# Rework of the tail of the hand-synchronised DLRM tower: last pair's transposes, spread of the last full unit, and context-layer operands

A Trainium2 kernel in raw Bass, reviewed for correctness before it was run.

## The reference

~~~python
import numpy as np
import jax
import jax.numpy as jnp
def _softmax(x, axis=-1):
    return jax.nn.softmax(x, axis=axis)
def _gelu(x):
    return jax.nn.gelu(x, approximate=True)
def _silu(x):
    return jax.nn.silu(x)
def _sigmoid(x):
    return jax.nn.sigmoid(x)
def _layernorm(x, axis=-1, eps=1e-05):
    m = jnp.mean(x, axis=axis, keepdims=True)
    v = jnp.var(x, axis=axis, keepdims=True)
    return (x - m) / jnp.sqrt(v + eps)
def _scatter_add(tgt, idx, src, axis=0):
    return tgt.at[idx].add(src)
def _segment_sum(src, seg, n):
    return jax.ops.segment_sum(src, seg, n)
kernel_name = 'mk_dlrm_tower_d1_rec_r8_1dcc26'
def setup_inputs(seed: int=0):
    np.random.seed(seed)
    _w = jnp.asarray
    def _rec_inputs():
        import jax
        import jax.numpy as jnp
        _tk = jax.random.key(seed)
        dense_ctx = jax.random.normal(jax.random.fold_in(_tk, 190), (512, 16), jnp.float32)
        ids = jnp.stack([jax.random.randint(jax.random.fold_in(_tk, 200 + f), (512,), 0, v, jnp.int32) for f, v in enumerate([12500, 1250, 12500, 1000, 12500, 1250, 1250, 1250, 1250, 12500, 12500, 1250, 1000, 1000, 1250, 1250, 12500, 12500, 1250, 1000, 12500, 1250, 1250, 1250, 1000, 1250, 1250, 1250, 1000, 1000, 1000, 1250])], axis=1)
        tbl_0 = 0.05 * jax.random.normal(jax.random.fold_in(_tk, 500 + 0), (12500, 256), jnp.float32)
        tbl_1 = 0.05 * jax.random.normal(jax.random.fold_in(_tk, 500 + 1), (1250, 256), jnp.float32)
        tbl_2 = 0.05 * jax.random.normal(jax.random.fold_in(_tk, 500 + 2), (12500, 256), jnp.float32)
        tbl_3 = 0.05 * jax.random.normal(jax.random.fold_in(_tk, 500 + 3), (1000, 256), jnp.float32)
        tbl_4 = 0.05 * jax.random.normal(jax.random.fold_in(_tk, 500 + 4), (12500, 256), jnp.float32)
        tbl_5 = 0.05 * jax.random.normal(jax.random.fold_in(_tk, 500 + 5), (1250, 256), jnp.float32)
        tbl_6 = 0.05 * jax.random.normal(jax.random.fold_in(_tk, 500 + 6), (1250, 256), jnp.float32)
        tbl_7 = 0.05 * jax.random.normal(jax.random.fold_in(_tk, 500 + 7), (1250, 256), jnp.float32)
        tbl_8 = 0.05 * jax.random.normal(jax.random.fold_in(_tk, 500 + 8), (1250, 256), jnp.float32)
        tbl_9 = 0.05 * jax.random.normal(jax.random.fold_in(_tk, 500 + 9), (12500, 256), jnp.float32)
        tbl_10 = 0.05 * jax.random.normal(jax.random.fold_in(_tk, 500 + 10), (12500, 256), jnp.float32)
        tbl_11 = 0.05 * jax.random.normal(jax.random.fold_in(_tk, 500 + 11), (1250, 256), jnp.float32)
        tbl_12 = 0.05 * jax.random.normal(jax.random.fold_in(_tk, 500 + 12), (1000, 256), jnp.float32)
        tbl_13 = 0.05 * jax.random.normal(jax.random.fold_in(_tk, 500 + 13), (1000, 256), jnp.float32)
        tbl_14 = 0.05 * jax.random.normal(jax.random.fold_in(_tk, 500 + 14), (1250, 256), jnp.float32)
        tbl_15 = 0.05 * jax.random.normal(jax.random.fold_in(_tk, 500 + 15), (1250, 256), jnp.float32)
        tbl_16 = 0.05 * jax.random.normal(jax.random.fold_in(_tk, 500 + 16), (12500, 256), jnp.float32)
        tbl_17 = 0.05 * jax.random.normal(jax.random.fold_in(_tk, 500 + 17), (12500, 256), jnp.float32)
        tbl_18 = 0.05 * jax.random.normal(jax.random.fold_in(_tk, 500 + 18), (1250, 256), jnp.float32)
        tbl_19 = 0.05 * jax.random.normal(jax.random.fold_in(_tk, 500 + 19), (1000, 256), jnp.float32)
        tbl_20 = 0.05 * jax.random.normal(jax.random.fold_in(_tk, 500 + 20), (12500, 256), jnp.float32)
        tbl_21 = 0.05 * jax.random.normal(jax.random.fold_in(_tk, 500 + 21), (1250, 256), jnp.float32)
        tbl_22 = 0.05 * jax.random.normal(jax.random.fold_in(_tk, 500 + 22), (1250, 256), jnp.float32)
        tbl_23 = 0.05 * jax.random.normal(jax.random.fold_in(_tk, 500 + 23), (1250, 256), jnp.float32)
        tbl_24 = 0.05 * jax.random.normal(jax.random.fold_in(_tk, 500 + 24), (1000, 256), jnp.float32)
        tbl_25 = 0.05 * jax.random.normal(jax.random.fold_in(_tk, 500 + 25), (1250, 256), jnp.float32)
        tbl_26 = 0.05 * jax.random.normal(jax.random.fold_in(_tk, 500 + 26), (1250, 256), jnp.float32)
        tbl_27 = 0.05 * jax.random.normal(jax.random.fold_in(_tk, 500 + 27), (1250, 256), jnp.float32)
        tbl_28 = 0.05 * jax.random.normal(jax.random.fold_in(_tk, 500 + 28), (1000, 256), jnp.float32)
        tbl_29 = 0.05 * jax.random.normal(jax.random.fold_in(_tk, 500 + 29), (1000, 256), jnp.float32)
        tbl_30 = 0.05 * jax.random.normal(jax.random.fold_in(_tk, 500 + 30), (1000, 256), jnp.float32)
        tbl_31 = 0.05 * jax.random.normal(jax.random.fold_in(_tk, 500 + 31), (1250, 256), jnp.float32)
        _rk = jax.random.fold_in(_tk, 7)
        W_top1 = 0.0441942 * jax.random.normal(jax.random.fold_in(_tk, 801), (512, 512), jnp.float32)
        W_top2 = 0.0441942 * jax.random.normal(jax.random.fold_in(_tk, 802), (512, 256), jnp.float32)
        W_top3 = 0.0625 * jax.random.normal(jax.random.fold_in(_tk, 803), (256, 1), jnp.float32)
        b_top1 = jnp.zeros((512,), jnp.float32)
        b_top2 = jnp.zeros((256,), jnp.float32)
        return (dense_ctx, ids, tbl_0, tbl_1, tbl_2, tbl_3, tbl_4, tbl_5, tbl_6, tbl_7, tbl_8, tbl_9, tbl_10, tbl_11, tbl_12, tbl_13, tbl_14, tbl_15, tbl_16, tbl_17, tbl_18, tbl_19, tbl_20, tbl_21, tbl_22, tbl_23, tbl_24, tbl_25, tbl_26, tbl_27, tbl_28, tbl_29, tbl_30, tbl_31, W_top1, b_top1, W_top2, b_top2, W_top3)
    dense_ctx, ids, tbl_0, tbl_1, tbl_2, tbl_3, tbl_4, tbl_5, tbl_6, tbl_7, tbl_8, tbl_9, tbl_10, tbl_11, tbl_12, tbl_13, tbl_14, tbl_15, tbl_16, tbl_17, tbl_18, tbl_19, tbl_20, tbl_21, tbl_22, tbl_23, tbl_24, tbl_25, tbl_26, tbl_27, tbl_28, tbl_29, tbl_30, tbl_31, W_top1, b_top1, W_top2, b_top2, W_top3 = _rec_inputs()
    def _L0_rec_setup():
        import jax, jax.numpy as jnp
        import numpy as np
        B, N, D = (1024, 32, 256)
        key = jax.random.key(seed)
        x = jax.random.normal(key, (B, N, D), dtype=jnp.float32)
        return {'x': x}
    _L0_rec_all = _L0_rec_setup()
    _L0_rec_in = {k: v for k, v in _L0_rec_all.items() if k in ()}
    del _L0_rec_all
    return {'dense_ctx': dense_ctx, 'ids': ids, 'tbl_0': tbl_0, 'tbl_1': tbl_1, 'tbl_2': tbl_2, 'tbl_3': tbl_3, 'tbl_4': tbl_4, 'tbl_5': tbl_5, 'tbl_6': tbl_6, 'tbl_7': tbl_7, 'tbl_8': tbl_8, 'tbl_9': tbl_9, 'tbl_10': tbl_10, 'tbl_11': tbl_11, 'tbl_12': tbl_12, 'tbl_13': tbl_13, 'tbl_14': tbl_14, 'tbl_15': tbl_15, 'tbl_16': tbl_16, 'tbl_17': tbl_17, 'tbl_18': tbl_18, 'tbl_19': tbl_19, 'tbl_20': tbl_20, 'tbl_21': tbl_21, 'tbl_22': tbl_22, 'tbl_23': tbl_23, 'tbl_24': tbl_24, 'tbl_25': tbl_25, 'tbl_26': tbl_26, 'tbl_27': tbl_27, 'tbl_28': tbl_28, 'tbl_29': tbl_29, 'tbl_30': tbl_30, 'tbl_31': tbl_31, 'W_top1': W_top1, 'b_top1': b_top1, 'W_top2': W_top2, 'b_top2': b_top2, 'W_top3': W_top3}
def reference(dense_ctx, ids, tbl_0, tbl_1, tbl_2, tbl_3, tbl_4, tbl_5, tbl_6, tbl_7, tbl_8, tbl_9, tbl_10, tbl_11, tbl_12, tbl_13, tbl_14, tbl_15, tbl_16, tbl_17, tbl_18, tbl_19, tbl_20, tbl_21, tbl_22, tbl_23, tbl_24, tbl_25, tbl_26, tbl_27, tbl_28, tbl_29, tbl_30, tbl_31, W_top1, b_top1, W_top2, b_top2, W_top3):
    import jax
    import jax.numpy as jnp
    def _L0_rec_ref(x):
        import jax, jax.numpy as jnp
        import numpy as np
        B, N, D = (1024, 32, 256)
        b, n, d = x.shape
        iu, ju = jnp.triu_indices(n, k=1)
        dots = jnp.einsum('bnd,bmd->bnm', x, x)
        return dots[:, iu, ju]
    e = jnp.stack([tbl_0[ids[:, 0]], tbl_1[ids[:, 1]], tbl_2[ids[:, 2]], tbl_3[ids[:, 3]], tbl_4[ids[:, 4]], tbl_5[ids[:, 5]], tbl_6[ids[:, 6]], tbl_7[ids[:, 7]], tbl_8[ids[:, 8]], tbl_9[ids[:, 9]], tbl_10[ids[:, 10]], tbl_11[ids[:, 11]], tbl_12[ids[:, 12]], tbl_13[ids[:, 13]], tbl_14[ids[:, 14]], tbl_15[ids[:, 15]], tbl_16[ids[:, 16]], tbl_17[ids[:, 17]], tbl_18[ids[:, 18]], tbl_19[ids[:, 19]], tbl_20[ids[:, 20]], tbl_21[ids[:, 21]], tbl_22[ids[:, 22]], tbl_23[ids[:, 23]], tbl_24[ids[:, 24]], tbl_25[ids[:, 25]], tbl_26[ids[:, 26]], tbl_27[ids[:, 27]], tbl_28[ids[:, 28]], tbl_29[ids[:, 29]], tbl_30[ids[:, 30]], tbl_31[ids[:, 31]]], axis=1)
    z = _L0_rec_ref(e)
    z = z.reshape(z.shape[0], -1)
    h = jnp.concatenate([z, dense_ctx], axis=1)
    h = jnp.maximum(h @ W_top1 + b_top1, 0.0)
    h = jnp.maximum(h @ W_top2 + b_top2, 0.0)
    y = h @ W_top3
    return y
_drawn_inputs = setup_inputs
def setup_inputs(seed=0):
    import zlib
    import numpy as np
    out = dict(_drawn_inputs(seed))
    spreads = {'b_top1': (0.0, 0.1), 'b_top2': (0.0, 0.1)}
    factors = {}
    for name, (base, spread) in spreads.items():
        noise = np.random.default_rng([zlib.crc32(name.encode()), seed]).standard_normal(out[name].shape)
        drawn = base * np.exp(spread * noise) if base else spread * noise
        out[name] = jnp.asarray(drawn.astype(out[name].dtype))
    for name, factor in factors.items():
        out[name] = (out[name] * factor).astype(out[name].dtype)
    return out
~~~

## The kernel before

This version passed the check below.

~~~python
from contextlib import ExitStack
import concourse.bass as bass
import numpy as np
from concourse import mybir
F32 = mybir.dt.float32
I32 = mybir.dt.int32
ALU = mybir.AluOpType
ACT = mybir.ActivationFunctionType
P = 128
B = 512
F = 32
D = 256
KD = D // P
CTX = 16
H1, H2 = 512, 256
KH1, KH2 = H1 // P, H2 // P
J = P // F
TILES = B // J
UNIT = 8
UNITS = TILES // UNIT
GRAM_PAIRS = TILES // 2
RING = 8
XT_RING = 8
S = F // 2
Q = 4
MM = S // Q
N = 128
WARM = 14
FIRST = 4
BATCHES = 4
BT = TILES // BATCHES
HOT = (1, 2)
LAST = BATCHES - 1
HOT_ROWS = (1000, 1000, 1000, 1250)
HF = len(HOT_ROWS)
HOT_FIELD = F - HF
CHUNKS = [-(-r // P) for r in HOT_ROWS]
CHUNK_AT = [sum(CHUNKS[:f]) for f in range(HF)]
MOST = max(CHUNKS)
def chunk_rows(f, c):
    return min(P, HOT_ROWS[f] - P * c)
A = 4
GATHERS = HOT_FIELD // A
PAIR = [p for b in range(BATCHES)
        for p in ([(b, v, i) for v in range(2) for i in range(GATHERS)] if b in HOT
                  else [(b, t) for t in range(BT // 2)])]
PAIRS = len(PAIR)
LAST_PAIR = PAIRS - 1
PLAIN = [p for p in range(PAIRS) if PAIR[p][0] not in HOT]
def gram_of(p):
    b, t = PAIR[p]
    return BT // 2 * b + t
def pairs_before(q):
    b, t = divmod(q, BT // 2)
    return PAIR.index((b, t // UNIT, GATHERS - 1) if b in HOT else (b, t)) + 1
GRAMS = []
for step in range(PAIRS):
    at = sum(map(len, GRAMS))
    due = [q for q in range(at, GRAM_PAIRS) if pairs_before(q) <= step]
    GRAMS.append(due[:2] if len(due) >= UNIT or (len(due) > 1 and PAIR[step][0] not in HOT) else due[:1])
STEP = {q: step for step in range(PAIRS) for q in GRAMS[step]}
ENDED = [[q // 4 for q in GRAMS[step] if q % 4 == 3] for step in range(PAIRS)]
TURN = []
for b in range(LAST):
    step = STEP[BT // 2 * b + BT // 2 - 1] + 2
    while max(map(len, GRAMS[step:step + 4])) > 1:
        step += 1
    TURN.append(step)
SHARE = 22
HOT_FROM = 6
def passes(step):
    layers = [{4: 16, 5: 4}.get(step - t, 10 if 0 <= step - t < 4 else 0) for t in TURN]
    return 4 + 8 * len(GRAMS[step]) + sum(layers)
HOT_LIST = [(HF * h + f, k, c) for h in range(len(HOT)) for f in range(HF) for k in range(KD) for c in range(CHUNKS[f])]
HOTS, at = [], 0
for step in range(PAIRS):
    many = max(0, (SHARE - passes(step)) // 2) if step >= HOT_FROM else 0
    HOTS.append(HOT_LIST[at:at + many])
    at += len(HOTS[-1])
HOT_BEGINS = {f: min(s for s in range(PAIRS) if any(x[0] == f for x in HOTS[s])) for f in range(HF * len(HOT))}
HOT_ENDS = {f: max(s for s in range(PAIRS) if any(x[0] == f for x in HOTS[s])) for f in range(HF * len(HOT))}
LAST_UNIT = UNITS - 1
CELLS = [(j, q) for j in range(J) for q in range(Q)]
DVE_CELLS, ACT_CELLS = CELLS[:9], CELLS[9:]
LAST_CELLS = [CELLS[:7], CELLS[7:13], CELLS[13:]]
LANE = np.arange(F)[:, None]
SLOT = np.arange(S)[None, :]
TAKES_UPPER = np.where(LANE < S, LANE >= SLOT, LANE - S < SLOT)
def samples(batch):
    return slice(batch * N, (batch + 1) * N)
def dlrm_tower(nc, table, ids, eye, takes_upper, ctx_t, w1z, w1c, b1, w2, b2, w3, y):
    with ExitStack() as stack:
        def sbuf(name, shape, dt=F32):
            return stack.enter_context(nc.sbuf_tensor(name, shape, dt))
        def psum(name, shape):
            return stack.enter_context(nc.psum_tensor(name, shape, F32))
        def sem(name):
            return stack.enter_context(nc.semaphore(name))
        ids_sb = sbuf("ids_sb", [P, B // J + 1], I32)
        row_number = sbuf("row_number", [P, B // J], I32)
        rows = sbuf("rows", [P, RING, D])
        identity = sbuf("identity", [P, P])
        b1_sb = sbuf("b1_sb", [P, KH1])
        b2_sb = sbuf("b2_sb", [P, KH2])
        w3_sb = sbuf("w3_sb", [P, KH2])
        upper_sb = sbuf("upper_sb", [P, UNIT, S], I32)
        row_number_t = sbuf("row_number_t", [P, len(HOT), F], I32)
        hot_number = sbuf("hot_number", [P, len(HOT), J, GATHERS], I32)
        ids_bc = sbuf("ids_bc", [P, J, HF, B // J + 1], I32)
        table_row = sbuf("table_row", [P, MOST], I32)
        hot_table = sbuf("hot_table", [P, sum(CHUNKS), D])
        one_hot = sbuf("one_hot", [P, 2, MOST, J, F])
        hot_xt = sbuf("hot_xt", [P, len(HOT), J, KD, F, F])
        xt = sbuf("xt", [P, XT_RING, 2, KD, P])
        slots = sbuf("slots", [P, 2, UNIT, F])
        z = sbuf("z", [P, MM, B])
        ctx_sb = sbuf("ctx_sb", [CTX, B])
        w1c_sb = sbuf("w1c_sb", [CTX, H1])
        w1z_sb = sbuf("w1z_sb", [P, MM, H1])
        w2_sb = sbuf("w2_sb", [P, KH1, H2])
        h1_sb = sbuf("h1_sb", [P, KH1, N])
        h2_sb = sbuf("h2_sb", [P, KH2, N])
        y_sb = sbuf("y_sb", [1, B])
        xt_ps = [psum(f"xt_ps{i}", [P, 2, KD, P]) for i in range(2)]
        gram_ps = [psum(f"gram_ps{i}", [P, UNIT, J, F]) for i in range(2)]
        mlp_ps = psum("mlp_ps", [P, 4, N])
        hot_ps = psum("hot_ps", [P, 2, J, KD, F])
        ids_loaded = sem("ids_loaded")
        identity_loaded = sem("identity_loaded")
        upper_loaded = sem("upper_loaded")
        ctx_loaded = sem("ctx_loaded")
        w1_loaded = sem("w1_loaded")
        b1_loaded = sem("b1_loaded")
        b2_loaded = sem("b2_loaded")
        w3_loaded = sem("w3_loaded")
        w2_loaded = sem("w2_loaded")
        ids_bc_loaded = sem("ids_bc_loaded")
        hot_loaded = [sem(f"hot_table{f}_loaded") for f in range(HF)]
        table_rows = sem("table_rows")
        one_hot_ready = sem("one_hot_ready")
        hot_done = sem("hot_fields_done")
        hot_copied = sem("hot_field_pairs_copied")
        turned = sem("row_numbers_turned")
        hot_numbered = sem("hot_numbered")
        numbered = sem("numbered")
        rows_landed = [sem(f"rows_landed{i}") for i in range(RING)]
        transposed = sem("pairs_transposed")
        xt_ready = [sem("xt_even_ready"), sem("xt_odd_ready")]
        last_xt_ready = [sem("xt_126_ready"), sem("xt_127_ready")]
        gram_ready = sem("gram_pairs_ready")
        blocks_ready = sem("blocks_ready")
        last_blocks_ready = sem("last_blocks_ready")
        slots_ready = sem("slots_ready")
        z_dve = sem("z_dve")
        z_act = sem("z_act")
        z_pool = sem("z_pool")
        h1_done = sem("h1_done")
        h1_ready = sem("h1_ready")
        h2_done = sem("h2_done")
        h2_ready = sem("h2_ready")
        y_done = sem("y_done")
        y_ready = sem("y_ready")
        y_stored = sem("y_stored")
        def h1_ps(batch, n):
            if batch == LAST and n < 2:
                return xt_ps[n][:, 0, 0, :]
            if batch == LAST:
                return gram_ps[0][:, UNIT // 2 * (n - 2)].rearrange("p j f -> p (j f)")
            return mlp_ps[:, n % 2, :]
        def tile_ps(n):
            return xt_ps[0][:, 0] if n == 2 * PAIRS - 1 else xt_ps[n // 2 % 2][:, n % 2]
        def product_ps(t):
            if t >= TILES - 2:
                return mlp_ps[:, t % 2, :]
            return gram_ps[t // UNIT % 2][:, t % UNIT].rearrange("p j f -> p (j f)")
        def h2_ps(batch, n):
            if batch == LAST and n == 1:
                return hot_ps[:, 0].rearrange("p j k f -> p (j k f)")[:, 0:N]
            return mlp_ps[:, 2 + n, :]
        def y_ps(batch):
            return mlp_ps[0:1, 0, :]
        def hot_place(pair):
            h, f = divmod(2 * pair, HF)
            return hot_xt[:, h, :, :, :, HOT_FIELD + f:HOT_FIELD + f + 2].rearrange("p j k s f -> p f (j k) s")
        block = stack.enter_context(nc.Block())
        @block.sync
        def _(sp):
            sp.dma_start(ids_sb[:], ids).then_inc(ids_loaded, 16)
            sp.dma_start(identity[:], eye).then_inc(identity_loaded, 16)
            def load_table(f):
                at = table.shape[0] - sum(HOT_ROWS[f:])
                full = HOT_ROWS[f] // P
                held = hot_table[:, CHUNK_AT[f]:CHUNK_AT[f + 1] if f + 1 < HF else sum(CHUNKS), :]
                sp.dma_start(held[:, 0:full, :], table[at:at + P * full, :].rearrange("(c p) d -> p c d", p=P)
                             ).then_inc(hot_loaded[f], 16)
                sp.dma_start(held[0:chunk_rows(f, full), full, :], table[at + P * full:at + HOT_ROWS[f], :]
                             ).then_inc(hot_loaded[f], 16)
            sp.wait_ge(transposed, 1)
            sp.dma_start(upper_sb[:], takes_upper).then_inc(upper_loaded, 16)
            sp.dma_start(ids_bc[:], ids.rearrange("(j f) t -> j f t", f=F)[None, :, HOT_FIELD:F, :]
                         .broadcast_to(ids_bc.shape)).then_inc(ids_bc_loaded, 16)
            load_table(0)
            sp.wait_ge(transposed, 3)
            load_table(1)
            sp.dma_start(ctx_sb[:], ctx_t).then_inc(ctx_loaded, 16)
            sp.dma_start(w1c_sb[:], w1c).then_inc(ctx_loaded, 16)
            sp.wait_ge(transposed, 6)
            load_table(2)
            sp.dma_start(w1z_sb[:], w1z).then_inc(w1_loaded, 16)
            sp.wait_ge(transposed, 9)
            load_table(3)
            sp.dma_start(b1_sb[:], b1).then_inc(b1_loaded, 16)
            sp.dma_start(w2_sb[:], w2.rearrange("(k p) n -> p k n", p=P)).then_inc(w2_loaded, 16)
            sp.dma_start(b2_sb[:], b2).then_inc(b2_loaded, 16)
            sp.dma_start(w3_sb[:], w3).then_inc(w3_loaded, 16)
            sp.wait_ge(y_ready, LAST + 1)
            sp.dma_start(y.rearrange("b o -> o b"), y_sb[:]).then_inc(y_stored, 16)
            sp.wait_ge(y_stored, 16)
        def spread(engine, copy, cells, done, u):
            engine.wait_ge(slots_ready, u + 1 if u < LAST_UNIT else u + 2)
            b, v = divmod(u, BT // UNIT)
            for j, q in cells:
                held = slots[F * j:F * j + F, u % 2, :, 0:S].rearrange("p g (m q) -> p m g q", q=Q)
                if b in HOT:
                    to = z[F * q:F * q + F, :, samples(b)].rearrange("p m (g j v) -> p m g j v", j=J, v=J)[:, :, :, j, v]
                else:
                    to = z[F * q:F * q + F].rearrange("p m (g j) -> p m g j", j=J)[:, :, UNIT * u:UNIT * (u + 1), j]
                last = copy(to, held[:, :, :, q])
            last.then_inc(done, 1)
        @block.gpsimd
        def _(pool):
            nc.gpsimd.iota(table_row[:], [[P, MOST]], base=0, channel_multiplier=1).then_inc(table_rows, 1)
            def gather(n, numbers):
                nc.gpsimd.indirect_dma_start(
                    rows[:, n % RING, :], None, table, bass.IndirectOffsetOnAxis(ap=numbers, axis=0),
                ).then_inc(rows_landed[n % RING], 16)
            for p in range(PAIRS):
                if p in (0, FIRST // 2):
                    pool.wait_ge(numbered, 1 if p == 0 else 2)
                if p >= RING // 2:
                    pool.wait_ge(transposed, p - RING // 2 + 1)
                b = PAIR[p][0]
                if b in HOT:
                    pool.wait_ge(hot_numbered, 1)
                for n in range(2):
                    if b in HOT:
                        v, i = PAIR[p][1:]
                        gather(2 * p + n, hot_number[:, HOT.index(b), 2 * v + n, i:i + 1])
                    else:
                        t = BT * b + 2 * PAIR[p][1] + n
                        gather(2 * p + n, row_number[:, t:t + 1])
            spread(pool, nc.gpsimd.tensor_copy, LAST_CELLS[2], z_pool, LAST_UNIT)
        def copy_pair(engine, copy, p):
            engine.wait_ge(transposed, p + 1)
            if PAIR[p][0] in HOT:
                b, v, i = PAIR[p]
                to = hot_xt[:, HOT.index(b), 2 * v:2 * v + 2, :, :, A * i:A * (i + 1)].rearrange("p j k s a -> p (j k) a s")
                held = xt_ps[p % 2][:].rearrange("p n k (a s) -> p (n k) a s", a=A)
                copy(to, held).then_inc(xt_ready[p % 2], 1)
                return
            place = PLAIN.index(p)
            if place >= XT_RING:
                engine.wait_ge(gram_ready, gram_of(PLAIN[place - XT_RING]) + 1)
            copy(xt[:, place % XT_RING], xt_ps[p % 2][:]).then_inc(xt_ready[p % 2], 1)
        LAST_PLACE = len(PLAIN) - 1
        def copy_last(engine, copy, i):
            engine.wait_ge(gram_ready, gram_of(PLAIN[LAST_PLACE - XT_RING]) + 1)
            engine.wait_ge(transposed, LAST_PAIR + 1 + i)
            copy(xt[:, LAST_PLACE % XT_RING, i], tile_ps(2 * LAST_PAIR + i)).then_inc(last_xt_ready[i], 1)
        def take_blocks(engine, copy, quadrants, u, tiles, pairs, done):
            engine.wait_ge(gram_ready, pairs)
            if u >= 2:
                engine.wait_ge(z_dve, u - 1)
                engine.wait_ge(z_act, u - 1)
            for j in quadrants:
                held = gram_ps[u % 2][F * j:F * j + F, tiles, j, :]
                if pairs == GRAM_PAIRS:
                    held = mlp_ps[F * j:F * j + F, 0:2, :].rearrange("p g (j f) -> p g j f", j=J)[:, :, j, :]
                last = copy(slots[F * j:F * j + F, u % 2, tiles, :], held)
            last.then_inc(done, 1)
        ALL, FIRST_SIX, LAST_TWO = slice(0, UNIT), slice(0, UNIT - 2), slice(UNIT - 2, UNIT)
        @block.vector
        def _(dve):
            def take_upper(u, tiles, taken, times):
                dve.wait_ge(upper_loaded, 16)
                dve.wait_ge(taken, times)
                nc.vector.copy_predicated(slots[:, u % 2, tiles, 0:S], upper_sb[:, tiles, :],
                                          slots[:, u % 2, tiles, S:F]).then_inc(slots_ready, 1)
            def relu2(batch, n):
                dve.wait_ge(b2_loaded, 16)
                dve.wait_ge(h2_done, batch * KH2 + (n + 1 if batch == LAST else KH2))
                nc.vector.tensor_scalar(h2_sb[:, n, 0:N], h2_ps(batch, n), b2_sb[:, n:n + 1], 0.0,
                                        ALU.add, ALU.max).then_inc(h2_ready, 1)
            def keep_y(batch):
                dve.wait_ge(y_done, batch + 1)
                nc.vector.tensor_copy(y_sb[0:1, samples(batch)], y_ps(batch)).then_inc(y_ready, 1)
            def unit(u):
                take_blocks(dve, nc.vector.tensor_copy, (0, 1), u, ALL, UNIT // 2 * (u + 1), blocks_ready)
                take_upper(u, ALL, blocks_ready, 2 * (u + 1))
                spread(dve, nc.vector.tensor_copy, DVE_CELLS, z_dve, u)
            dve.wait_ge(ids_loaded, 16)
            for tiles in (slice(0, FIRST), slice(FIRST, TILES)):
                some = ids_sb[:, tiles]
                nc.vector.tensor_tensor(row_number[:, tiles], some, ids_sb[:, TILES:TILES + 1].broadcast_to(some.shape),
                                        ALU.add).then_inc(numbered, 1)
            dve.wait_ge(numbered, 2)
            for h, b in enumerate(HOT):
                done = nc.vector.transpose(row_number_t[:, h, :], row_number[:, BT * b:BT * (b + 1)])
            done.then_inc(turned, 1)
            dve.wait_ge(turned, 1)
            for a in range(A):
                for j in range(J):
                    done = nc.vector.tensor_copy(hot_number[F * a:F * a + F, :, j, :],
                                                 row_number_t[F * j:F * j + F, :, a:HOT_FIELD:A])
            done.then_inc(hot_numbered, 1)
            def mark(field):
                h, f = divmod(field, HF)
                c = CHUNKS[f]
                if field == 0:
                    dve.wait_ge(ids_bc_loaded, 16)
                    dve.wait_ge(table_rows, 1)
                if field >= 2:
                    dve.wait_ge(hot_done, field - 1)
                to = one_hot[:, field % 2, 0:c]
                number = ids_bc[:, :, f, BT * HOT[h]:BT * (HOT[h] + 1)]
                nc.vector.tensor_tensor(to, number[:, None].broadcast_to(to.shape),
                                        table_row[:, 0:c, None, None].broadcast_to(to.shape),
                                        ALU.is_equal).then_inc(one_hot_ready, 1)
            for p in range(LAST_PAIR):
                if p % 2 == 0:
                    copy_pair(dve, nc.vector.tensor_copy, p)
                for u in ENDED[p]:
                    unit(u)
                for field in HOT_BEGINS:
                    if p == (HOT_ENDS[field - 2] + 1 if field >= 2 else HOT_FROM - 2):
                        mark(field)
                for batch in range(LAST):
                    if p == TURN[batch] + KH1:
                        for n in range(KH2):
                            relu2(batch, n)
                    if p == TURN[batch] + KH1 + 1:
                        keep_y(batch)
            copy_last(dve, nc.vector.tensor_copy, 0)
            take_blocks(dve, nc.vector.tensor_copy, (0, 1), LAST_UNIT, FIRST_SIX, GRAM_PAIRS - 1, blocks_ready)
            take_upper(LAST_UNIT, FIRST_SIX, blocks_ready, 2 * UNITS)
            take_blocks(dve, nc.vector.tensor_copy, (0, 1), LAST_UNIT, LAST_TWO, GRAM_PAIRS, last_blocks_ready)
            take_upper(LAST_UNIT, LAST_TWO, last_blocks_ready, 2)
            spread(dve, nc.vector.tensor_copy, LAST_CELLS[0], z_dve, LAST_UNIT)
            for n in range(KH2):
                relu2(LAST, n)
            keep_y(LAST)
        @block.scalar
        def _(act):
            def relu1(batch, n):
                act.wait_ge(b1_loaded, 16)
                act.wait_ge(h1_done, batch * KH1 + (n + 1))
                nc.scalar.activation(h1_sb[:, n, 0:N], h1_ps(batch, n), ACT.Relu,
                                     bias=b1_sb[:, n:n + 1]).then_inc(h1_ready, 1)
            def copy_hot(pair):
                act.wait_ge(hot_done, 2 * (pair + 1))
                nc.scalar.copy(hot_place(pair), hot_ps[:].rearrange("p f j k s -> p f (j k) s")).then_inc(hot_copied, 1)
            for p in range(LAST_PAIR):
                for pair in range(HF * len(HOT) // 2):
                    if p == HOT_ENDS[2 * pair + 1] + 1:
                        copy_hot(pair)
                for u in ENDED[p]:
                    take_blocks(act, nc.scalar.copy, (2, 3), u, ALL, UNIT // 2 * (u + 1), blocks_ready)
                if p % 2 == 1:
                    copy_pair(act, nc.scalar.copy, p)
                for u in ENDED[p - 1] if p else []:
                    spread(act, nc.scalar.copy, ACT_CELLS, z_act, u)
                for batch in range(LAST):
                    if TURN[batch] <= p < TURN[batch] + KH1:
                        relu1(batch, p - TURN[batch])
            take_blocks(act, nc.scalar.copy, (2, 3), LAST_UNIT, FIRST_SIX, GRAM_PAIRS - 1, blocks_ready)
            copy_last(act, nc.scalar.copy, 1)
            take_blocks(act, nc.scalar.copy, (2, 3), LAST_UNIT, LAST_TWO, GRAM_PAIRS, last_blocks_ready)
            spread(act, nc.scalar.copy, LAST_CELLS[1], z_act, LAST_UNIT)
            for n in range(KH1):
                relu1(LAST, n)
        @block.tensor
        def _(pe):
            def transpose(n):
                pe.wait_ge(rows_landed[n % RING], 16 * (n // RING + 1))
                for k in range(KD):
                    done = nc.tensor.transpose(tile_ps(n)[:, k, :], rows[:, n % RING, k * P:(k + 1) * P], identity[:])
                return done
            def transposes(p):
                if p >= 2:
                    pe.wait_ge(xt_ready[p % 2], p // 2)
                transpose(2 * p)
                transpose(2 * p + 1).then_inc(transposed, 1)
            def last_transposes():
                pe.wait_ge(xt_ready[1], LAST_PAIR // 2)
                transpose(2 * LAST_PAIR).then_inc(transposed, 1)
                pe.wait_ge(xt_ready[0], LAST_PAIR // 2 + 1)
                transpose(2 * LAST_PAIR + 1).then_inc(transposed, 1)
            def product(t):
                b, rest = divmod(t, BT)
                for k in range(KD):
                    if b in HOT:
                        v, g = divmod(rest, UNIT)
                        x = hot_xt[:, HOT.index(b), v, k, J * g:J * (g + 1), :].rearrange("p s f -> p (s f)")
                    else:
                        x = xt[:, PLAIN.index(PAIR.index((b, rest // 2))) % XT_RING, t % 2, k, :]
                    done = nc.tensor.matmul(product_ps(t), x, x, start=(k == 0), stop=(k == KD - 1))
                return done
            def hot(field, k, c):
                h, f = divmod(field, HF)
                if k == 0 and c == 0:
                    if h == 0:
                        pe.wait_ge(hot_loaded[f], 32)
                    pe.wait_ge(one_hot_ready, field + 1)
                    if field >= 2 and field % 2 == 0:
                        pe.wait_ge(hot_copied, field // 2)
                r = chunk_rows(f, c)
                done = nc.tensor.matmul(hot_ps[:, field % 2, :, k, :], hot_table[0:r, CHUNK_AT[f] + c, k * P:(k + 1) * P],
                                        one_hot[0:r, field % 2, c], start=(c == 0), stop=(c == CHUNKS[f] - 1))
                if k == KD - 1 and c == CHUNKS[f] - 1:
                    done.then_inc(hot_done, 1)
            def gram(q):
                u = q // 4
                last = pairs_before(q) - 1
                if q // (BT // 2) in HOT:
                    if q % UNIT == 0:
                        pe.wait_ge(xt_ready[0], last // 2 + 1)
                        pe.wait_ge(xt_ready[1], (last + 1) // 2)
                        pe.wait_ge(hot_copied, HF // 2 * (HOT.index(q // (BT // 2)) + 1))
                else:
                    pe.wait_ge(xt_ready[last % 2], last // 2 + 1)
                if q % 4 == 0 and u >= 2:
                    pe.wait_ge(blocks_ready, 2 * (u - 1))
                product(2 * q)
                product(2 * q + 1).then_inc(gram_ready, 1)
            def last_gram():
                pe.wait_ge(y_ready, LAST)
                pe.wait_ge(last_xt_ready[0], 1)
                product(TILES - 2)
                pe.wait_ge(last_xt_ready[1], 1)
                product(TILES - 1).then_inc(gram_ready, 1)
            def context(batch, n):
                pe.wait_ge(ctx_loaded, 32)
                if batch and n == 0:
                    pe.wait_ge(y_ready, batch)
                nc.tensor.matmul(h1_ps(batch, n), w1c_sb[:, n * P:(n + 1) * P], ctx_sb[:, samples(batch)],
                                 start=True, stop=False)
            def z_complete(batch):
                pe.wait_ge(w1_loaded, 16)
                pe.wait_ge(z_dve, BT // UNIT * (batch + 1))
                pe.wait_ge(z_act, BT // UNIT * (batch + 1))
                if batch == LAST:
                    pe.wait_ge(z_pool, 1)
            def layer1(batch, n):
                for m in range(MM):
                    done = nc.tensor.matmul(h1_ps(batch, n), w1z_sb[:, m, n * P:(n + 1) * P], z[:, m, samples(batch)],
                                            start=False, stop=(m == MM - 1))
                done.then_inc(h1_done, 1)
            def layer2(batch, n, chunks):
                pe.wait_ge(w2_loaded, 16)
                for k in chunks:
                    pe.wait_ge(h1_ready, batch * KH1 + (k + 1))
                    last = nc.tensor.matmul(h2_ps(batch, n), w2_sb[:, k, n * P:(n + 1) * P],
                                            h1_sb[:, k, 0:N], start=(k == 0), stop=(k == KH1 - 1))
                    if k == KH1 - 1:
                        last.then_inc(h2_done, 1)
            def layer3(batch):
                pe.wait_ge(w3_loaded, 16)
                for k in range(KH2):
                    pe.wait_ge(h2_ready, batch * KH2 + (k + 1 if batch == LAST else KH2))
                    last = nc.tensor.matmul(y_ps(batch), w3_sb[:, k:k + 1], h2_sb[:, k, 0:N], start=(k == 0),
                                            stop=(k == KH2 - 1))
                last.then_inc(y_done, 1)
            pe.wait_ge(identity_loaded, 16)
            for p in range(LAST_PAIR):
                transposes(p)
                for q in GRAMS[p]:
                    gram(q)
                for batch in range(LAST):
                    n = p - TURN[batch]
                    if 0 <= n < KH1:
                        if n == 0:
                            z_complete(batch)
                        if n:
                            pe.wait_ge(h1_ready, batch * KH1 + n)
                        context(batch, n)
                        layer1(batch, n)
                    if n == KH1:
                        pe.wait_ge(h1_ready, batch * KH1 + KH1)
                        for i in range(KH2):
                            layer2(batch, i, range(KH1))
                    if n == KH1 + 1:
                        layer3(batch)
                for field, k, c in HOTS[p]:
                    hot(field, k, c)
            gram(GRAM_PAIRS - 2)
            last_transposes()
            last_gram()
            pe.wait_ge(last_xt_ready[0], 1)
            pe.wait_ge(last_xt_ready[1], 1)
            pe.wait_ge(blocks_ready, 2 * LAST_UNIT)
            for n in range(KH1):
                context(LAST, n)
            for _ in range(WARM):
                nc.tensor.transpose(hot_ps[:, 1].rearrange("p j k f -> p (j k f)")[:, 0:N], identity[:], identity[:])
            z_complete(LAST)
            layer1(LAST, 0)
            for k in range(KH1):
                if k + 1 < KH1:
                    layer1(LAST, k + 1)
                for n in range(KH2):
                    layer2(LAST, n, [k])
            layer3(LAST)
def kernel(**inputs):
    import concourse.bacc as bacc
    from concourse.bass_utils import run_bass_kernel_spmd
    tables = [np.asarray(inputs[f"tbl_{f}"]) for f in range(F)]
    first_row = np.concatenate([[0], np.cumsum([t.shape[0] for t in tables])[:-1]]).astype(np.int32)
    w1 = np.asarray(inputs["W_top1"])
    pair_row = np.zeros((F, F), np.int64)
    pair_row[np.triu_indices(F, k=1)] = np.arange(F * (F - 1) // 2)
    w1z = np.zeros((P, MM, H1), w1.dtype)
    for lane in range(F):
        for slot in range(S):
            other = slot + S * int(TAKES_UPPER[lane, slot])
            if lane != other and not (lane >= S and other == lane - S):
                w1z[F * (slot % Q) + lane, slot // Q] = w1[pair_row[min(lane, other), max(lane, other)]]
    arrays = {
        "table": np.concatenate(tables),
        "ids": np.concatenate([np.asarray(inputs["ids"]).reshape(B // J, P).T, np.tile(first_row, J)[:, None]], axis=1),
        "eye": np.eye(P, dtype=np.float32),
        "takes_upper": np.repeat(np.tile(TAKES_UPPER.astype(np.int32), (J, 1))[:, None, :], UNIT, axis=1),
        "ctx_t": np.ascontiguousarray(np.asarray(inputs["dense_ctx"]).T),
        "w1z": w1z,
        "w1c": np.ascontiguousarray(w1[F * (F - 1) // 2:]),
        "b1": np.ascontiguousarray(np.asarray(inputs["b_top1"]).reshape(KH1, P).T),
        "w2": np.asarray(inputs["W_top2"]),
        "b2": np.ascontiguousarray(np.asarray(inputs["b_top2"]).reshape(KH2, P).T),
        "w3": np.ascontiguousarray(np.asarray(inputs["W_top3"]).reshape(KH2, P).T),
    }
    nc = bacc.Bacc("TRN2", target_bir_lowering=False, num_devices=1)
    drams = [nc.dram_tensor(f"in_{name}", a.shape, mybir.dt.from_np(a.dtype), kind="ExternalInput").ap()
             for name, a in arrays.items()]
    y = nc.dram_tensor("out_y", (B, 1), F32, kind="ExternalOutput").ap()
    dlrm_tower(nc, *drams, y)
    result = run_bass_kernel_spmd(nc, [{f"in_{name}": a for name, a in arrays.items()}], core_ids=[0])
    return result.results[0]["out_y"]
~~~

## The change

The change shortens the serial tail after the last gathers. Pair 59's transposes move up into step 58; tile 119 goes to the idle `hot_ps` bank, so it no longer waits for pair 58 to leave `xt_ps[0]`. The spread of unit 14 moves from VectorE and ScalarE to GpSimd, which has finished its gathers by then, so the other two engines can go straight to the last unit. The context operands are widened to 128 zero-filled partitions so that the context matmul uses the full contraction height with the same result.

~~~diff
--- before.py
+++ after.py
@@ -113,10 +113,10 @@
         hot_xt = sbuf("hot_xt", [P, len(HOT), J, KD, F, F])
         xt = sbuf("xt", [P, XT_RING, 2, KD, P])
         slots = sbuf("slots", [P, 2, UNIT, F])
         z = sbuf("z", [P, MM, B])
-        ctx_sb = sbuf("ctx_sb", [CTX, B])
-        w1c_sb = sbuf("w1c_sb", [CTX, H1])
+        ctx_sb = sbuf("ctx_sb", [P, B])
+        w1c_sb = sbuf("w1c_sb", [P, H1])
         w1z_sb = sbuf("w1z_sb", [P, MM, H1])
         w2_sb = sbuf("w2_sb", [P, KH1, H2])
         h1_sb = sbuf("h1_sb", [P, KH1, N])
         h2_sb = sbuf("h2_sb", [P, KH2, N])
@@ -128,8 +128,9 @@
         ids_loaded = sem("ids_loaded")
         identity_loaded = sem("identity_loaded")
         upper_loaded = sem("upper_loaded")
         ctx_loaded = sem("ctx_loaded")
+        ctx_cleared = sem("ctx_cleared")
         w1_loaded = sem("w1_loaded")
         b1_loaded = sem("b1_loaded")
         b2_loaded = sem("b2_loaded")
         w3_loaded = sem("w3_loaded")
@@ -167,9 +168,11 @@
             if batch == LAST:
                 return gram_ps[0][:, UNIT // 2 * (n - 2)].rearrange("p j f -> p (j f)")
             return mlp_ps[:, n % 2, :]
         def tile_ps(n):
-            return xt_ps[0][:, 0] if n == 2 * PAIRS - 1 else xt_ps[n // 2 % 2][:, n % 2]
+            if n == 2 * PAIRS - 1:
+                return hot_ps[:, 0].rearrange("p j k f -> p (j k f)").rearrange("p (k s) -> p k s", k=KD)
+            return xt_ps[n // 2 % 2][:, n % 2]
         def product_ps(t):
             if t >= TILES - 2:
                 return mlp_ps[:, t % 2, :]
             return gram_ps[t // UNIT % 2][:, t % UNIT].rearrange("p j f -> p (j f)")
@@ -201,10 +204,11 @@
                          .broadcast_to(ids_bc.shape)).then_inc(ids_bc_loaded, 16)
             load_table(0)
             sp.wait_ge(transposed, 3)
             load_table(1)
-            sp.dma_start(ctx_sb[:], ctx_t).then_inc(ctx_loaded, 16)
-            sp.dma_start(w1c_sb[:], w1c).then_inc(ctx_loaded, 16)
+            sp.wait_ge(ctx_cleared, 1)
+            sp.dma_start(ctx_sb[0:CTX, :], ctx_t).then_inc(ctx_loaded, 16)
+            sp.dma_start(w1c_sb[0:CTX, :], w1c).then_inc(ctx_loaded, 16)
             sp.wait_ge(transposed, 6)
             load_table(2)
             sp.dma_start(w1z_sb[:], w1z).then_inc(w1_loaded, 16)
             sp.wait_ge(transposed, 9)
@@ -248,8 +252,10 @@
                         gather(2 * p + n, hot_number[:, HOT.index(b), 2 * v + n, i:i + 1])
                     else:
                         t = BT * b + 2 * PAIR[p][1] + n
                         gather(2 * p + n, row_number[:, t:t + 1])
+            pool.wait_ge(transposed, PAIRS + 1)
+            spread(pool, nc.gpsimd.tensor_copy, CELLS, z_pool, LAST_UNIT - 1)
             spread(pool, nc.gpsimd.tensor_copy, LAST_CELLS[2], z_pool, LAST_UNIT)
         def copy_pair(engine, copy, p):
             engine.wait_ge(transposed, p + 1)
             if PAIR[p][0] in HOT:
@@ -296,14 +302,17 @@
                 nc.vector.tensor_copy(y_sb[0:1, samples(batch)], y_ps(batch)).then_inc(y_ready, 1)
             def unit(u):
                 take_blocks(dve, nc.vector.tensor_copy, (0, 1), u, ALL, UNIT // 2 * (u + 1), blocks_ready)
                 take_upper(u, ALL, blocks_ready, 2 * (u + 1))
-                spread(dve, nc.vector.tensor_copy, DVE_CELLS, z_dve, u)
+                if u < LAST_UNIT - 1:
+                    spread(dve, nc.vector.tensor_copy, DVE_CELLS, z_dve, u)
             dve.wait_ge(ids_loaded, 16)
             for tiles in (slice(0, FIRST), slice(FIRST, TILES)):
                 some = ids_sb[:, tiles]
                 nc.vector.tensor_tensor(row_number[:, tiles], some, ids_sb[:, TILES:TILES + 1].broadcast_to(some.shape),
                                         ALU.add).then_inc(numbered, 1)
+            nc.vector.memset(ctx_sb[:], 0.0)
+            nc.vector.memset(w1c_sb[:], 0.0).then_inc(ctx_cleared, 1)
             dve.wait_ge(numbered, 2)
             for h, b in enumerate(HOT):
                 done = nc.vector.transpose(row_number_t[:, h, :], row_number[:, BT * b:BT * (b + 1)])
             done.then_inc(turned, 1)
@@ -339,9 +348,9 @@
                         for n in range(KH2):
                             relu2(batch, n)
                     if p == TURN[batch] + KH1 + 1:
                         keep_y(batch)
-            copy_last(dve, nc.vector.tensor_copy, 0)
+            copy_last(dve, nc.vector.tensor_copy, 1)
             take_blocks(dve, nc.vector.tensor_copy, (0, 1), LAST_UNIT, FIRST_SIX, GRAM_PAIRS - 1, blocks_ready)
             take_upper(LAST_UNIT, FIRST_SIX, blocks_ready, 2 * UNITS)
             take_blocks(dve, nc.vector.tensor_copy, (0, 1), LAST_UNIT, LAST_TWO, GRAM_PAIRS, last_blocks_ready)
             take_upper(LAST_UNIT, LAST_TWO, last_blocks_ready, 2)
@@ -367,14 +376,15 @@
                     take_blocks(act, nc.scalar.copy, (2, 3), u, ALL, UNIT // 2 * (u + 1), blocks_ready)
                 if p % 2 == 1:
                     copy_pair(act, nc.scalar.copy, p)
                 for u in ENDED[p - 1] if p else []:
-                    spread(act, nc.scalar.copy, ACT_CELLS, z_act, u)
+                    if u < LAST_UNIT - 1:
+                        spread(act, nc.scalar.copy, ACT_CELLS, z_act, u)
                 for batch in range(LAST):
                     if TURN[batch] <= p < TURN[batch] + KH1:
                         relu1(batch, p - TURN[batch])
+            copy_last(act, nc.scalar.copy, 0)
             take_blocks(act, nc.scalar.copy, (2, 3), LAST_UNIT, FIRST_SIX, GRAM_PAIRS - 1, blocks_ready)
-            copy_last(act, nc.scalar.copy, 1)
             take_blocks(act, nc.scalar.copy, (2, 3), LAST_UNIT, LAST_TWO, GRAM_PAIRS, last_blocks_ready)
             spread(act, nc.scalar.copy, LAST_CELLS[1], z_act, LAST_UNIT)
             for n in range(KH1):
                 relu1(LAST, n)
@@ -392,9 +402,9 @@
                 transpose(2 * p + 1).then_inc(transposed, 1)
             def last_transposes():
                 pe.wait_ge(xt_ready[1], LAST_PAIR // 2)
                 transpose(2 * LAST_PAIR).then_inc(transposed, 1)
-                pe.wait_ge(xt_ready[0], LAST_PAIR // 2 + 1)
+                pe.wait_ge(hot_copied, HF * len(HOT) // 2)
                 transpose(2 * LAST_PAIR + 1).then_inc(transposed, 1)
             def product(t):
                 b, rest = divmod(t, BT)
                 for k in range(KD):
@@ -445,12 +455,13 @@
                 nc.tensor.matmul(h1_ps(batch, n), w1c_sb[:, n * P:(n + 1) * P], ctx_sb[:, samples(batch)],
                                  start=True, stop=False)
             def z_complete(batch):
                 pe.wait_ge(w1_loaded, 16)
-                pe.wait_ge(z_dve, BT // UNIT * (batch + 1))
-                pe.wait_ge(z_act, BT // UNIT * (batch + 1))
+                units = BT // UNIT * (batch + 1) - (batch == LAST)
+                pe.wait_ge(z_dve, units)
+                pe.wait_ge(z_act, units)
                 if batch == LAST:
-                    pe.wait_ge(z_pool, 1)
+                    pe.wait_ge(z_pool, 2)
             def layer1(batch, n):
                 for m in range(MM):
                     done = nc.tensor.matmul(h1_ps(batch, n), w1z_sb[:, m, n * P:(n + 1) * P], z[:, m, samples(batch)],
                                             start=False, stop=(m == MM - 1))
@@ -472,8 +483,10 @@
                 last.then_inc(y_done, 1)
             pe.wait_ge(identity_loaded, 16)
             for p in range(LAST_PAIR):
                 transposes(p)
+                if p == LAST_PAIR - 1:
+                    last_transposes()
                 for q in GRAMS[p]:
                     gram(q)
                 for batch in range(LAST):
                     n = p - TURN[batch]
@@ -492,9 +505,8 @@
                         layer3(batch)
                 for field, k, c in HOTS[p]:
                     hot(field, k, c)
             gram(GRAM_PAIRS - 2)
-            last_transposes()
             last_gram()
             pe.wait_ge(last_xt_ready[0], 1)
             pe.wait_ge(last_xt_ready[1], 1)
             pe.wait_ge(blocks_ready, 2 * LAST_UNIT)
~~~

## The check

The check is the build for the chip, then a run in the instruction-level simulator with its race detector on. The run must end, and the outputs must be finite and agree with the reference within bounds. The ways it can end:

A. it passes
B. a data race: two accesses to the same memory (SBUF, PSUM or DRAM) that nothing orders, a PSUM bank conflict among them
C. a semaphore race: a wait that different increments can meet, or an increment or clear that is not ordered with a wait and can change what the wait sees
D. deadlock or hang: instructions wait on each other for ever, whether the build finds the cycle, the simulator stops, or the run times out
E. NaN or inf turns up in an output or on the way
F. wrong values: finite, but they differ from the reference by more than the check allows
G. a read of memory that was never written or still holds another tile's data, or an access out of bounds
H. the build refuses the kernel: no space, an operand or instruction that the hardware rules do not allow, or a check of the builder such as low-precision accumulation
I. the chip stops the program with an error

## The review, before the run

The schedule constants give PAIRS = 60, LAST_PAIR = 59 and TURN = [18, 38, 51]. Unit 14 ends at step 56, step 58 runs gram 61, and grams 62 and 63 run after the loop. The hot matmuls end at step 35, and ScalarE's fourth `copy_hot` runs at p = 36.

**`blocks_ready` (least trusted).** VectorE and ScalarE both increment it. ScalarE's `spread(14)` used to wait on `slots_ready`, which kept it from running ahead of VectorE, and that spread is gone. If ScalarE reached 16 increments while VectorE had 14, PE's `pe.wait_ge(blocks_ready, 2 * LAST_UNIT)` (30) would pass early. `context(LAST, 2)` would then overwrite `gram_ps[0]` before VectorE had read unit 14.
- ScalarE's 16th increment needs `gram_ready` ≥ 63, so gram 62 must be done.
- Gram 62 waits `xt_ready[0]` ≥ 30, which is VectorE's `copy_pair(58)`. That comes after `unit(14)` in VectorE's program.
- VectorE's 16th increment follows its own wait for 30 in `take_upper(14)`.
- PE also waits `y_ready` ≥ 3 and `last_xt_ready[1]`, both after `unit(14)` on VectorE.

The first 30 increments are therefore fixed.

**Spread counts.** Units 0..13 and 15 give 15 increments each on `z_dve` and `z_act`. `z_complete(LAST)` asks 16 − 1 = 15. GpSimd increments `z_pool` for units 14 and 15, and the wait is 2. Earlier batches still ask 4, 8 and 12. `take_blocks` for unit 15 asks 14, which is unit 13, the previous user of `slots[:, 1]`.

**`slots[:, 0]`.** GpSimd waits `slots_ready` ≥ 15, which is `take_upper(14)`. Nobody writes that half afterwards, because unit 15 uses half 1. The `z` columns are disjoint: 448..479 for unit 14, 480..511 for unit 15. `CELLS` covers all 16 quadrant pairs. The earlier version already ran cross-quadrant GpSimd copies, and all operands are in SBUF.

**`hot_ps` for tile 119.** The view is 4·2·32 = 256 columns split into 2×128, inside the one bank. `pe.wait_ge(hot_copied, HF * len(HOT) // 2)` asks 4, so ScalarE's last read is over. VectorE's `copy_last(..., 1)` waits `transposed` ≥ 61. The warm-up transposes and `layer2(LAST, 1)` come after PE's `last_xt_ready[1]` wait. No bank conflict remains, and no open accumulation group shares the bank. The Trainium skill's PSUM page says a first matmul clears written-bits over the whole bank, but all hot groups ended at step 35.

**`xt_ps`.** Tile 118 enters `xt_ps[1]` after `xt_ready[1]` ≥ 29, which is pair 57. ScalarE reads it before signalling `last_xt_ready[0]`. The removed `xt_ready[0]` ≥ 30 wait also protected `xt_ps[0]` from `context(LAST, 0)`; `gram(62)` makes that same wait earlier in PE order.

**`xt` slot 7.** Both `copy_last` calls wait `gram_ready` ≥ 56, so gram 55 has read pair 51. `last_gram` waits each half separately.

**Deadlock.** At step 58 PE needs the rows of pair 59, which GpSimd gathers once `transposed` ≥ 56. It also needs ScalarE's `copy_pair(57)`, which needs `transposed` ≥ 58 and `gram_ready` ≥ 54; ScalarE's preceding `take_blocks(14)` needs gram 59, done at step 56. GpSimd's wait for 61 (59 + 2) is reached within PE's step 58 and comes after the last gather. No cycle.

**Context operands.** VectorE clears both tensors, the second memset increments `ctx_cleared`, and SP waits for it before the two DMAs. One increment on the last of several in-order VectorE instructions is the existing idiom here. PE waits `ctx_loaded` ≥ 32, and it is also ordered after the memsets through `xt_ready[0]`. Rows 16..127 are written zeros on both operands, so the sum is unchanged and finite. SBUF cost is the same: free sizes did not grow, and a short tensor already reserves those bytes on every partition.

**Build.** Eight PSUM banks as before, one extra semaphore, legal shapes on the new slices. Subtracting a bool still gives an int.

Chances: A 91%, B 3%, C 2%, D 1%, E 0.5%, F 1%, G 0.5%, H 0.8%, I 0.2%.

Forecast: A.

## The result

The version passed the check. It also gave the right result on a Trainium2 chip.

## An earlier try

An earlier version of this change failed with a data race:

~~~text
RaceCondition: Serialization hazard (Pool instruction with Q7 core 2 reading SBUF partitions 32-47 then Pool instruction with Q7 core 0 reading SBUF partitions 32-47): the earlier instruction completes at semaphore $124 >= 240 and engine Pool has only waited for $124 >= 224 when the current instruction issues; two Q7 cores both reading, or both writing, the same 16 SBUF partitions at the same time can corrupt data and hang the Pool engine (seen on trn2 hardware). Make the Pool engine wait for the earlier instruction's completion before it issues the current one.
Earlier instruction:
I-510 :  PL DMACopy out=[dt.float32@rows_set+512:[[2048, 128], [1, 256]]] in=[dt.float32@in_table_set:[[256, 128000], [1, 256]], dt.int32@row_number_set+122:[[128, 128], [1, 1]], R[Pool_last_index_508]] queue=qPoolDynamic mode=Copy oob_is_err=True cce_op=AluOpType.bypass single_packet=False ant_dge_precooked=False  update:S[rows_landed2]+=16
Current instruction:
I-533 :  PL TensorCopy out=[dt.float32@z_set+449:[[2048, 32], [512, 4], [4, 8]]] in=[dt.float32@slots_set+16384:[[512, 32], [4, 4], [32, 8]]] 
~~~

From that version to this one:

~~~diff
--- before.py
+++ after.py
@@ -253,6 +253,7 @@
                     else:
                         t = BT * b + 2 * PAIR[p][1] + n
                         gather(2 * p + n, row_number[:, t:t + 1])
+            pool.wait_ge(transposed, PAIRS + 1)
             spread(pool, nc.gpsimd.tensor_copy, CELLS, z_pool, LAST_UNIT - 1)
             spread(pool, nc.gpsimd.tensor_copy, LAST_CELLS[2], z_pool, LAST_UNIT)
         def copy_pair(engine, copy, p):
~~~

## Which parts matter

Each of these was run through the same check:

- the change without its part at lines 171 to 206 (from `return xt_ps[0][:, 0] if n == 2 * PAIRS - 1 else xt_ps[n // 2 % 2][:, `) of the kernel before: was refused by the build ("AssertionError: in_.size() = 8192, out.size() = 65536 in_.shape = (16, 512), out.shape = (128, 512) /   line 553, in kernel: dlrm_tower(nc, *drams, y) /   line 187, in dlrm_tower: @block.sync")
- the change without its part at lines 252 to 306 (from `spread(pool, nc.gpsimd.tensor_copy, LAST_CELLS[2], z_pool, LAST_UNIT)`) of the kernel before: deadlocked ("DeadlockException: Deadlock detected! / simulate(): machine quiescent with 5 timeline(s) still parked — deadlock: /   core 0 I-1016: parked on SemWait { wait: SyncWait { sync_type: semaphore, id: 130, ant_name: Some("pairs_transposed"), wait_mode: sem_ge_imm, wait_value: Some(14), wait_reg: None }, receive_overhead_ns: 4 }")
- the change without its part at lines 449 to 496 (from `pe.wait_ge(z_dve, BT // UNIT * (batch + 1))`) of the kernel before: deadlocked ("DeadlockException: Deadlock detected! / simulate(): machine quiescent with 7 timeline(s) still parked — deadlock: /   core 0 I-1300: parked on SemWait { wait: SyncWait { sync_type: semaphore, id: 142, ant_name: Some("h1_done"), wait_mode: sem_ge_imm, wait_value: Some(13), wait_reg: None }, receive_overhead_ns: 8 }")

## Why

**GpSimd's early spread: decided by the earlier try.** Unit 14's spread only waits `slots_ready` ≥ 15, which rests on gram 59. PE issues gram 59 in step 56, after `transposes(56)`, so that chain covers gathers 0..113 only.

The earlier try lacked `pool.wait_ge(transposed, PAIRS + 1)` and failed. Its `DMACopy` reads `row_number_set+122`. Pair 57 is trip 13 of batch 3, so its first tile is 96 + 26 = 122 and n = 114, the first gather not covered. Gather 114 lands as 16·(114 // 8 + 1) = 240 on `rows_landed[2]`. The tool says Pool had waited only for 224, which is gather 106.

The `TensorCopy` writes column 449 = 448 + 1 from partition 0 and reads from partition 16384 / 512 = 32. That is cell (1, 0) of unit 14.

In the passing version the count on `transposed` is 59 for pairs 0..58, plus one each for tiles 118 and 119, which makes 61. PE waits `rows_landed` before every transpose, so 61 implies that all 120 gathers have landed. A wait for `PAIRS` would leave gather 119 open (not run). The kernel before did not need the wait, because its only GpSimd spread waited `slots_ready` ≥ 17, which lies behind the last transposes.

**Spread counts: decided by a run.** `z_dve` and `z_act` now reach 15 each, since unit 14 went to `z_pool`. With the part at 449 to 496 left out, PE still asks 16. In code order, `z_complete(LAST)` stands before `layer1(LAST, 0)`, whose increment takes `h1_done` to 13. ScalarE's `relu1(LAST, 0)` waits for 3·4 + 1 = 13, the parked wait shown. So ScalarE waits on PE, and PE waits for a 16th `z_dve` that nobody gives. `pe.wait_ge(z_pool, 2)` is needed as well: a wait for 1 would be met by unit 14 alone (not run).

**Context operands: decided by two runs.** Without the part at 171 to 206 the DMA of (16, 512) into (128, 512) is refused, so the slices `[0:CTX, :]` must go with the wider tiles.

The part at 252 to 306 holds the memsets and the `ctx_cleared` increment. Without it, SP stops at `sp.wait_ge(ctx_cleared, 1)`, which stands before `load_table(2)`. From step 6 PE issues five hot matmuls a step. Fields 0 and 1 take 32, so field 2 begins in step 12, where `hot` waits on `hot_loaded[2]`. PE has then done `transposes(12)` and `transposed` stays at 13. The parked wait for 14 fits ScalarE's `copy_pair(13)` and GpSimd's p = 17 alike. PE waits for SP, and SP for an increment that is gone.

**Places closed by code alone (not run).**
- Tile 119 in `hot_ps`: `pe.wait_ge(hot_copied, HF * len(HOT) // 2)` asks all 4 copies, so ScalarE has finished reading. PE has already made the same wait for 4 in `gram(32)`, at step 37, so this line repeats an order that holds without it.
- `blocks_ready` ≥ 30 while ScalarE no longer waits in unit 14's spread: ScalarE's 16th increment needs gram 62, which needs VectorE's `copy_pair(58)`, which follows `unit(14)`.
- `xt_ps[0]` before `context(LAST, 0)`: gram 62 still waits `xt_ready[0]` ≥ 30.

**Not settled.**
- The two deadlocked runs say little about the rest of their parts. The one at 252 to 306 stops long before the tail.
- In the run without 449 to 496 ScalarE got past its last spread with `last_transposes()` in its old place. The move is therefore not needed to reach that point.
- `CELLS` issues copies such as (0, 0) and (0, 1) with no written wait, although both read partitions 0–31. No hazard was reported there; the tool message is about two Q7 cores reading the same 16 partitions, and both copies read from partition 0.

## On a chip

The version gave the right result on a Trainium2 chip, but nothing shown says how many runs that covers. The Trainium skill's GPSIMD Engine Reference says that consecutive Pool instructions do not synchronise the Q7 cores, and the tool message says that two cores reading the same 16 partitions at the same time can corrupt data and hang the engine.

## The review in hindsight

The forecast was right. One step that a run bears out is the count "`z_complete(LAST)` asks 16 − 1 = 15. GpSimd increments `z_pool` for units 14 and 15, and the wait is 2": the run without lines 449 to 496, where PE still asked 16, deadlocked. The wait for 2 was not taken away in a run that got that far.

There is one real flaw. The review closed the new GpSimd copies with "The earlier version already ran cross-quadrant GpSimd copies, and all operands are in SBUF." It took the old ordering as given. The old copies waited `slots_ready` ≥ 17, behind every gather; the new ones wait 15, which covers gathers only up to 113.

What saves them is `pool.wait_ge(transposed, PAIRS + 1)`. The review looked at that line only as a deadlock risk and never said what it orders. Asking which gathers are still in flight when the first copy issues would have shown it: the last `transposed` wait in the gather loop is for 59 − 4 + 1 = 56.

`blocks_ready` was named least trusted. Its argument holds by the code, but no run isolated it.

## What to carry to other kernels

When a unit of work changes engine, recount every semaphore it used to raise and every one it raises now, and change the waits on both to match: a wait one too high hangs the tail, and a wait one too low lets a reader start early. When a new wait goes into a load queue, check that its increment exists, because every later load in that queue depends on it.
